# A change to a kernel

A Trainium2 kernel in raw Bass. Each change is traced through the code before it is run; then its result is given, and at the end why.

## The inputs

From the reference program:

~~~python
kernel_name = 'mk_adaln_ffn_d1_seqx_r2_412dc3'
~~~

The reference program's inputs, by name, type and shape:

~~~text
x: float32 [32, 128, 512]
itok_B_0_63: int32 [32]
L0_cond_W: float32 [64, 512, 512]
L0_cond_b: float32 [64, 512]
L0_ffn_w_gate: float32 [1536, 512]
L0_ffn_w_up: float32 [1536, 512]
L0_ffn_w_down: float32 [512, 1536]
~~~

## The kernel

This version passes the check below. Parts that the changes do not touch are left out, as marked.

~~~python
from contextlib import ExitStack
import concourse.bass as bass
from concourse import mybir
B, S, H = 32, 128, 512
CATS = 64
INNER = 1536
BLOCK = 32
P = 128
CHUNK = 512
CHUNKS = B * S // CHUNK
BPC = CHUNK // S
KH = H // P
NT = INNER // P
ROW = NT * CHUNK
PIECE_TILES = 3
PIECE = PIECE_TILES * CHUNK
Q = NT // PIECE_TILES
PIECES = Q * CHUNKS
WCOLS = INNER * H // P
WBLOCKS = WCOLS // BLOCK
TILE_BLOCKS = 512 // BLOCK
SLICES = 3
WSLICES = WCOLS // 512
BANKS = 6
PASS1 = (6, 5, 6, 5, 6, 6, 0, 0)
LEAD = 8
RING = 4
SPILLED = 19
KEPT = PIECES - SPILLED
AHEAD = 6
PASS2 = {5: (0, 0, 3, 4), 6: (4, 4, 4, 4), 7: (4, 4, 1, 0)}
MSLOTS = 4
ACT_MAG = 3
ACT_QMAX = 32767.0
W_QMAX = 7.0
TINY = 1e-12
ROUND = 1.5 * 2.0 ** 23
ROUND32 = ROUND * 32
RMAX = bass.bass_isa.ReduceOp.max
def adaln_ffn(nc, x, cats, cond_w, cond_b, w_gate, w_up, w_down, out):
    f32, f16, i16 = mybir.dt.float32, mybir.dt.float16, mybir.dt.int16
    i32, u16, bf16 = mybir.dt.int32, mybir.dt.uint16, mybir.dt.bfloat16
    ALU, ACT, AX = mybir.AluOpType, mybir.ActivationFunctionType, mybir.AxisListType
    gate_dram = nc.dram_tensor("gate_scratch", (PIECES, P, PIECE), f32, kind="Internal").ap()
    up_dram = nc.dram_tensor("up_scratch", (PIECES, P, PIECE), f32, kind="Internal").ap()
    prod_dram = nc.dram_tensor("product_scratch", (SPILLED, P, PIECE), f32, kind="Internal").ap()
    ctx = ExitStack()
    with ctx:
        arena = ctx.enter_context(nc.sbuf_tensor("arena", [P, 207 * 1024], mybir.dt.uint8))
        base = nc.sbuf_base - 207 * 1024
        def place(name, offset, shape, dt):
            return nc.alloc_sbuf_tensor_at(name, [P] + shape, dt, offset=base + offset)
        K = 1024
        wt_gate = place("wt_gate", 0, [2, KH, INNER], f16)
# ... lines 55 to 65 left out
        act_codes = place("act_codes", 0, [PIECES, PIECE], i16)
        wt_up = place("wt_up", 96 * K, [2, KH, INNER], f16)
        wt_down = place("wt_down", 120 * K, [2, NT, H], f16)
        w_ring = place("w_ring", 96 * K, [BPC, KH, H], f32)
        x_ring = place("x_ring", 128 * K, [BPC, H], f32)
        xt = place("xt", 136 * K, [2, KH, S], f32)
        R = 144 * K
        wf = place("wf", R, [WSLICES, 512], f32)
        ws = place("ws", R + 24 * K, [SLICES, 512], f32)
        wparts = place("wparts", R + 30 * K, [SLICES, 2, 512], f16)
        stage = place("stage", R + 36 * K, [2, PIECE_TILES, CHUNK], f32)
        gate_ring = place("gate_ring", R, [RING, PIECE], f32)
# ... lines 78 to 93 left out
        C = R + 56 * K
        wstep = place("wstep", C, [3, WBLOCKS], f32)
        wrecip = place("wrecip", C + 2304, [3, WBLOCKS], f32)
        ident32 = place("ident32", C + 4608, [P], f32)
        ident16 = place("ident16", C + 5120, [P], f16)
        bias = place("bias", C + 5376, [B, KH], f32)
        cat_f = place("cat_f", C + 5888, [B], f32)
# ... lines 101 to 107 left out
        NS = 48
# ... lines 109 to 111 left out
        def cond_chunk_at(i):
            last = isinstance(i, int) and i == CHUNKS - 1
            return cond_last[:, 0:1, :, :] if last else cond_head[:, bass.ds(i, 1), :, :]
        def xq_at(i, part):
            last = isinstance(i, int) and i == CHUNKS - 1
            return xq_last[:, 0:1, part, :, :] if last else xq_head[:, bass.ds(i, 1), part, :, :]
        def act_piece(n):
            return act_codes[:, bass.ds(n, 1), :].rearrange("p a n -> p (a n)")
        def gate_piece(j):
            return (j + LEAD) % PIECES
        def product_at(j):
            if j >= PIECES - RING:
                return gate_ring[:, j % RING, :]
            return prod_ring[:, j % RING, :] if j < SPILLED + RING else prod_kept[:, j - SPILLED - RING, :]
        def back_slot(k):
            return (k + RING) % AHEAD
        def up_slot(p):
            return (p + AHEAD - 1) % AHEAD
        def max_piece(k):
            return (k - 2) % PIECES if k < 2 else k if k < PIECES - 2 else k - PIECES + 2
        def up_again(q):
            return up_ring[:, up_slot(PIECES - 4 + q % 2), :]
        def gate_again(q):
            return (gate_odd if q % 2 else gate_even)[:, :]
        def o_slot(h, q):
            if h == 0:
                return o_even[:, q, :, :, :]
            return o_odd_head[:, q, :, :, :] if q < Q // 2 else o_odd_tail[:, q - Q // 2, :, :, :]
        def stored(n, side):
            return 16 * (PIECES // 2 * side + Q // 2 * (n // Q) + n % Q // 2 + 1)
        def mag_by_act(j):
            return j % ACT_MAG == 0
        def mags_to(j):
            return sum(mag_by_act(i) == mag_by_act(j) for i in range(j + 1))
        def due(count, at, of):
            return -(-(at + 1) * count // of) + -at * count // of
        names = iter(range(NS))
        def scalar_column():
            n = next(names)
            return scal[:, n:n + 1]
        psum = [ctx.enter_context(nc.psum_tensor(f"bank{n}", [P, CHUNK], f32)) for n in range(6)]
        wt_bank = ctx.enter_context(nc.psum_tensor("wt_bank", [P, 2, KH, P], f16))
        bias_bank = ctx.enter_context(nc.psum_tensor("bias_bank", [P, 512], f32))
        def down_bank(h, r):
            if h == 0:
                return psum[r][:, :]
            if r < 2:
                return psum[BPC + r][:, :]
            if r == 2:
                return wt_bank[:, :, :, :].rearrange("p h k n -> p (h k n)").bitcast(f32)
            return bias_bank[:, :]
        def sem(name):
            return ctx.enter_context(nc.semaphore(name))
        idx_in, bias_in, wgate_in, wup_in = sem("idx_in"), sem("bias_in"), sem("wgate_in"), sem("wup_in")
        w_in = [sem(f"w_in{n}") for n in range(BPC)]
        x_in = [sem(f"x_in{n}") for n in range(BPC)]
        consts, idents = sem("consts"), sem("idents")
        onehot_made, bias_summed, bias_ready = sem("onehot_made"), sem("bias_summed"), sem("bias_ready")
        x_turned, x_copied = sem("x_turned"), sem("x_copied")
        cond_done, cond_copied = sem("cond_done"), sem("cond_copied")
        w_scaled, w_rounded, w_stepped = sem("w_scaled"), sem("w_rounded"), sem("w_stepped")
        w_high, w_low, w_turned, wt_ready = sem("w_high"), sem("w_low"), sem("w_turned"), sem("wt_ready")
        wscale_ready = sem("wscale_ready")
        wblocks_maxed = sem("wblocks_maxed")
        wdown_tile_in, wdown_maxed = sem("wdown_tile_in"), sem("wdown_maxed")
        wdown_in = [sem(f"wdown_in{m}") for m in range(KH)]
        xcode_made, xhigh_made, xq_ready = sem("xcode_made"), sem("xhigh_made"), sem("xq_ready")
        tile_done, tile_copied, piece_maxed = sem("tile_done"), sem("tile_copied"), sem("piece_maxed")
        part_maxed = sem("part_maxed")
        stage_out = [sem(f"stage_out{n}") for n in range(2)]
        gate_in = [sem(f"gate_in{n}") for n in range(RING)]
        code_made, sig_made, sigq_made = sem("code_made"), sem("sig_made"), sem("sigq_made")
        neg_made, mag_vector, mag_scalar = sem("neg_made"), sem("mag_vector"), sem("mag_scalar")
        product_made = sem("product_made")
        product_out = [sem(f"product_out{n}") for n in range(RING)]
        back_in = [sem(f"back_in{n}") for n in range(AHEAD)]
        act_made = sem("act_made")
        up_in = [sem(f"up_in{n}") for n in range(AHEAD)]
        umag_made, max_used = sem("umag_made"), sem("max_used")
        up_again_in = [sem(f"up_again_in{n}") for n in range(2)]
# ... lines 192 to 212 left out
        R_X, R_GATE, R_ACT, R_UP, R_PROD = 1, 2, 3, 4, 5
# ... lines 214 to 218 left out
        def piece_rows(dram, n):
            return dram[bass.ds(n, 1), :, :].rearrange("a p n -> (a p) n")
        def held(eng, value):
            if not isinstance(value, int):
                eng.compute_val(value)
            return value
        block = ctx.enter_context(nc.Block())
        @block.sync
        def _(sp):
            def load_x_batch(i, r, first):
                b = BPC * i + r
                if not first:
                    turned = held(sp, b - BPC + 1)
                    sp.wait_ge(idx_in, 16)
                    sp.wait_ge(x_turned, turned)
                sp.dma_start(x_ring[:, r, :],
                             x_flat[bass.ds(b, 1), :, :].rearrange("a s d -> (a s) d")).then_inc(x_in[r], 16)
            def load_w_batch(i, r, first):
                b = BPC * i + r
                cat = sp.value_load(cat_id[0:1, bass.ds(b, 1)], min_val=0, max_val=CATS - 1)
                sp.wait_ge(idx_in, 16)
                if not first:
                    sp.wait_ge(cond_done, b - BPC + 1)
                sp.dma_start(w_ring[:, r, :, :],
                             cond_w[bass.ds(cat, 1), :, :].rearrange("a (k p) h -> p (a k) h", p=P))\
                    .then_inc(w_in[r], 16)
            sp.dma_start(cat_id[0:1, :], cats.rearrange("(a n) -> a n", a=1)).then_inc(idx_in, 16)
            load_x_batch(0, 0, True)
            sp.wait_ge(idx_in, 16)
            for r in range(BPC):
                load_w_batch(0, r, True)
                if r < BPC - 1:
                    load_x_batch(0, r + 1, True)
            def load_chunk(i, gate_part):
                for r in range(BPC):
                    load_x_batch(i, r, False)
                    load_w_batch(i, r, False)
                    if gate_part is not None and r % 2 == 1:
                        at = SLICES * (gate_part + r // 2)
                        sp.dma_start(wf[:, at:at + SLICES, :], wg_view[:, at:at + SLICES, :]).then_inc(wgate_in, 16)
            load_chunk(1, 0)
            load_chunk(2, 2)
            with sp.Fori(3, CHUNKS) as i:
                load_chunk(i, None)
            sp.wait_ge(w_stepped, WSLICES)
            sp.dma_start(wf[:, :, :], wu_view).then_inc(wup_in, 16)
            with sp.Fori(0, KH) as m:
                sp.wait_ge(idx_in, 16)
                sp.wait_ge(wdown_maxed, m + 1)
                sp.dma_start(wd_tile[:, :], wd_view[:, bass.ds(m, 1), :].rearrange("p a i -> p (a i)"))\
                    .then_inc(wdown_tile_in, 16)
            sp.wait_ge(w_stepped, 2 * WSLICES)
            for m in range(KH):
                sp.dma_start(wf_down[:, m, :], wd_view[:, m, :]).then_inc(wdown_in[m], 16)
            def load_gate(j):
                n = gate_piece(j)
                sp.wait_ge(stage_out[n % Q % 2], stored(n, 0))
                sp.dma_start(gate_ring[:, j % RING, :], piece_rows(gate_dram, n)).then_inc(gate_in[j % RING], 16)
            def store_product(j):
                sp.wait_ge(product_made, j + 1)
                sp.dma_start(piece_rows(prod_dram, j), prod_ring[:, j % RING, :]).then_inc(product_out[j % RING], 16)
            sp.wait_ge(w_scaled, 3 * WSLICES)
            for j in range(RING):
                load_gate(j)
# ... lines 283 to 302 left out
            def load_gate_again(n, q):
                sp.dma_start(gate_again(q), piece_rows(gate_dram, n)).then_inc(gate_again_in[q % 2], 16)
            def load_again(n, q):
                sp.dma_start(up_again(q), piece_rows(up_dram, n)).then_inc(up_again_in[q % 2], 16)
                load_gate_again(n, q)
            def load_x(b, r):
                sp.dma_start(x_res[:, r % 2, :], x_flat[bass.ds(b, 1), :, :].rearrange("a s d -> (a s) d"))\
                    .then_inc(xres_in[r % 2], 16)
            for n in range(2):
# ... lines 312 to 321 left out
            for n in range(Q + 1, 2 * Q + 1):
                sp.wait_ge(ucode_made, n + 1)
                sp.wait_ge(sgn_made, n + 1)
                load_again(n + 2, n)
            def finish_chunk(i, pairs_left, last):
                for r in range(BPC):
                    if r < pairs_left:
# ... lines 329 to 335 left out
                    sp.wait_ge(y_made, made)
                    sp.dma_start(out[bass.ds(BPC * i + r, 1), :, :].rearrange("a s h -> (a s) h"),
                                 y_out[:, r % 2, :]).then_inc(y_out_done[r % 2], 16)
                    if not last or r < 2:
                        load_x(BPC * i + r + 2, r)
            with sp.Fori(0, CHUNKS - 3) as i:
                finish_chunk(i, BPC, False)
            finish_chunk(CHUNKS - 3, 1, False)
            finish_chunk(CHUNKS - 2, 0, False)
            finish_chunk(CHUNKS - 1, 0, True)
            for r in range(2):
                sp.wait_ge(y_out_done[r], 16 * B // 2)
        @block.gpsimd
        def _(pool):
            nc.gpsimd.iota(part_i[:, :], pattern=[[0, 1]], base=0, channel_multiplier=1).then_inc(consts, 1)
            nc.gpsimd.memset(ident32[:, :], 0.0).then_inc(idents, 1)
            nc.gpsimd.memset(ident16[:, :], 0.0).then_inc(idents, 1)
            pool.wait_ge(idents, 2)
            for ident in (ident32, ident16):
                nc.gpsimd.affine_select(out=ident[:, :], in_=ident[:, :], compare_op=ALU.not_equal, fill=1.0,
                                        base=0, pattern=[[-1, P]], channel_multiplier=1).then_inc(idents, 1)
            def over_partitions(which):
                pool.wait_ge(part_max, which + 1)
                nc.gpsimd.partition_all_reduce(am[which], pm[which], P, RMAX).then_inc(all_max, 1)
            for which in range(PROD + 1):
                over_partitions(which)
        @block.scalar
        def _(act):
            act.dma_start(cat_row[0:CATS, :], cats.rearrange("(a n) -> a n", a=1).to_broadcast([CATS, B]))\
                .then_inc(bias_in, 16)
            act.dma_start(bias_rows[0:CATS, :], cond_b).then_inc(bias_in, 16)
            def copy_xt(i, r, first):
                b = BPC * i + r
                act.wait_ge(x_turned, b + 1)
                if not first or r >= 2:
                    act.wait_ge(cond_done, b - 1)
                nc.scalar.activation(xt[:, r % 2, :, :], psum[4 + r % 2][:, :].rearrange("p (k s) -> p k s", k=KH),
                                     ACT.Copy).then_inc(x_copied, 1)
            def high_part(w, it, j, first):
                n = WSLICES * w + SLICES * it + j
                act.wait_ge(w_stepped, n + 1)
                if not first:
                    act.wait_ge(w_turned, n - SLICES + 1)
                nc.scalar.activation(wparts[:, j, 0, :], ws[:, j, :], ACT.Copy, scale=w_mul[w])\
                    .then_inc(w_high, 1)
            def copy_wt(w, it, j):
                n = WSLICES * w + SLICES * it + j
                act.wait_ge(w_turned, n + 1)
                if w < 2:
                    dst = (wt_gate, wt_up)[w][:, :, :, bass.ds((SLICES * it + j) * P, P)]
                else:
                    dst = wt_down[:, :, 4 * j:4 * j + 4, bass.ds(it * P, P)]
                nc.scalar.activation(dst, wt_bank[:, :, :, :], ACT.Copy).then_inc(wt_ready, 1)
            def cond_chunk(i, first, weights, first_slice=False):
                for r in range(BPC):
                    copy_xt(i, r, first)
                    if weights and r == 0 and not first_slice:
                        copy_wt(0, i - 5, SLICES - 1)
                    if weights and r >= 1:
                        high_part(0, i - 4, r - 1, first_slice)
                    if weights and r >= 2:
                        copy_wt(0, i - 4, r - 2)
            cond_chunk(0, True, False)
            with act.Fori(1, 4) as i:
                cond_chunk(i, False, False)
            act.wait_ge(wscale_ready, 1)
            cond_chunk(4, False, True, True)
            with act.Fori(5, CHUNKS) as i:
                cond_chunk(i, False, True)
            copy_wt(0, KH - 1, SLICES - 1)
            def copy_tile(i, n, first, dram, side):
                q, t = n // PIECE_TILES, NT * i + n
                done = 16 * (Q // 2) * i + 16 * (q // 2)
                if n % PIECE_TILES == 0 and (not first or q >= 2):
                    act.wait_ge(stage_out[q % 2], done)
                    act.wait_ge(piece_maxed, Q * i + q - 1)
                act.wait_ge(tile_done, t + 1)
                nc.scalar.activation(stage[:, q % 2, n % PIECE_TILES, :], psum[n % BANKS][:, :], ACT.Copy)\
                    .then_inc(tile_copied, 1)
                if n % PIECE_TILES == PIECE_TILES - 1:
                    act.wait_ge(tile_copied, t + 1)
                    act.dma_start(piece_rows(dram, Q * i + q - side * PIECES),
                                  stage[:, q % 2, :, :].rearrange("p t c -> p (t c)")).then_inc(stage_out[q % 2], 16)
            def gate_chunk(i, first, w, late):
                it = i if w == 1 else i - 4
                for n in range(NT):
                    copy_tile(i, n, first, gate_dram, 0)
                    if late:
                        if n == 7:
                            act.wait_ge(wscale_ready, w + 1)
                        if 7 <= n < 7 + SLICES:
                            high_part(w, it, n - 7, False)
                        if n >= NT - SLICES:
                            copy_wt(w, it, n - NT + SLICES)
                    else:
                        if n % 4 == 1:
                            high_part(w, it, n // 4, False)
                        if n % 4 == 3:
                            copy_wt(w, it, n // 4)
            gate_chunk(0, True, 1, True)
            with act.Fori(1, 4) as i:
                gate_chunk(i, False, 1, False)
            gate_chunk(4, False, 2, True)
            with act.Fori(5, CHUNKS) as i:
                gate_chunk(i, False, 2, False)
            def gate_code(j):
                act.wait_ge(scale_ready, R_GATE)
                act.wait_ge(gate_in[j % RING], 16 * (j // RING) + 16)
                if j >= 2:
                    act.wait_ge(sig_made, j - 1)
                    act.wait_ge(mag_scalar if mag_by_act(j - 2) else mag_vector, mags_to(j - 2))
                nc.scalar.activation(code[:, j % 2, :], gate_ring[:, j % RING, :], ACT.Copy, scale=k_g)\
                    .then_inc(code_made, 1)
            def sigmoid(j):
                act.wait_ge(code_made, j + 1)
                if j >= 2:
                    act.wait_ge(sigq_made, j - 1)
                nc.scalar.activation(sig[:, j % 2, :], code[:, j % 2, :], ACT.Sigmoid, scale=s_g)\
                    .then_inc(sig_made, 1)
            def code_magnitude(j):
                act.wait_ge(code_made, j + 1)
                if j >= 2:
                    act.wait_ge(product_made, j - 1)
                nc.scalar.activation(cmag[:, j % 2, :], code[:, j % 2, :], ACT.Abs).then_inc(mag_scalar, 1)
            j = 0
            for c in range(CHUNKS):
                for n in range(NT):
                    copy_tile(CHUNKS + c, n, False, up_dram, 1)
                    if j < PIECES and due(PASS1[c], n, NT):
                        if j == 0:
                            gate_code(0)
                        if j + 1 < PIECES:
                            gate_code(j + 1)
                        sigmoid(j)
                        if mag_by_act(j):
                            code_magnitude(j)
                        j += 1
            assert j == PIECES
            def up_magnitude(k):
                if k < 2:
                    src = stage[:, k, :, :].rearrange("p t c -> p (t c)")
                else:
                    act.wait_ge(up_in[up_slot(k - 2)], 16 * ((k - 2) // AHEAD) + 16)
                    src = up_ring[:, up_slot(k - 2), :]
                if k >= MSLOTS:
                    act.wait_ge(max_used, k - MSLOTS + 1)
                nc.scalar.activation(umag[:, k % MSLOTS, :], src, ACT.Abs, scale=k_u).then_inc(umag_made, 1)
            act.wait_ge(scale_ready, R_UP)
            for k in range(PIECES):
                up_magnitude(k)
            def up_codes(i, first):
                for q in range(Q):
                    act.wait_ge(gate_again_in[q % 2], 32 * i + (16 if q < 2 else 32))
                    if not first or q >= 2:
                        act.wait_ge(signed_made, Q * i + q - 1)
                    nc.scalar.activation(sgn[:, q % 2, :], gate_again(q), ACT.Sign).then_inc(sgn_made, 1)
                    if not first or q >= 2:
                        act.wait_ge(up_again_in[q % 2], 32 * i + (0 if q < 2 else 16))
                    if not first or q >= 2:
                        act.wait_ge(o_ready, Q * i + q - 1)
                    nc.scalar.activation(ocode[:, q % 2, :], up_again(q), ACT.Copy, scale=k_u)\
                        .then_inc(ucode_made, 1)
            act.wait_ge(umag_made, PIECES)
            up_codes(0, True)
            with act.Fori(1, CHUNKS) as i:
                up_codes(i, False)
        @block.tensor
        def _(pe):
            pe.wait_ge(idents, 4)
            def turn_x(i, r, first):
                b = BPC * i + r
                pe.wait_ge(x_in[r], 16 * i + 16)
                if not first or r >= 2:
                    pe.wait_ge(x_copied, b - 1)
                for k in range(KH):
                    mm = nc.tensor.transpose(psum[4 + r % 2][:, k * S:(k + 1) * S],
                                             x_ring[:, r, k * P:(k + 1) * P], ident32[:, :])
                mm.then_inc(x_turned, 1)
            def cond_matmul(i, r, first):
                b = BPC * i + r
                pe.wait_ge(x_copied, b + 1)
                pe.wait_ge(w_in[r], 16 * i + 16)
                if not first:
                    pe.wait_ge(cond_copied, b - BPC + 1)
                for m in range(KH):
                    for k in range(KH):
                        mm = nc.tensor.matmul(psum[r][:, m * S:(m + 1) * S], w_ring[:, r, k, m * P:(m + 1) * P],
                                              xt[:, r % 2, k, :], start=(k == 0), stop=(k == KH - 1))
                mm.then_inc(cond_done, 1)
            def turn_w(w, it, j, first):
                n = WSLICES * w + SLICES * it + j
                pe.wait_ge(w_low, n + 1)
                if not first:
                    pe.wait_ge(wt_ready, n)
                for h in range(2):
                    for k in range(4):
                        mm = nc.tensor.transpose(wt_bank[:, h, k, :], wparts[:, j, h, k * P:(k + 1) * P], ident16[:, :])
                mm.then_inc(w_turned, 1)
            def cond_chunk(i, first, last, weights):
                for r in range(BPC):
                    if r < BPC - 1:
                        turn_x(i, r + 1, first)
                    elif not last:
                        turn_x(i + 1, 0, False)
                    cond_matmul(i, r, first)
                    if weights and r >= 1:
                        turn_w(0, i - 4, r - 1, isinstance(i, int) and i == 4 and r == 1)
            turn_x(0, 0, True)
            pe.wait_ge(onehot_made, 1)
            for m in range(KH):
                mm = nc.tensor.matmul(bias_bank[:, m * B:(m + 1) * B], bias_rows[0:CATS, m * P:(m + 1) * P],
                                      onehot[0:CATS, :], start=True, stop=True)
            mm.then_inc(bias_summed, 1)
            cond_chunk(0, True, False, False)
            with pe.Fori(1, 4) as i:
                cond_chunk(i, False, False, False)
            cond_chunk(4, False, False, True)
            with pe.Fori(5, CHUNKS - 1) as i:
                cond_chunk(i, False, False, True)
            cond_chunk(CHUNKS - 1, False, True, True)
            def tile_matmul(i, c, n, wt, first):
                t = NT * i + n
                if not first or n >= BANKS:
                    pe.wait_ge(tile_copied, t - BANKS + 1)
                bank = psum[n % BANKS]
                for k in range(KH):
                    if first and n == 0:
                        pe.wait_ge(xq_ready, k + 1)
                    w_hi, w_lo = (wt[:, h, k, n * P:(n + 1) * P] for h in range(2))
                    x_hi, x_lo = (xq_at(c, h)[:, :, k, :].rearrange("p a s -> p (a s)") for h in range(2))
                    nc.tensor.matmul(bank[:, :], w_hi, x_hi, start=(k == 0), stop=False)
                    nc.tensor.matmul(bank[:, :], w_hi, x_lo, start=False, stop=False)
                    mm = nc.tensor.matmul(bank[:, :], w_lo, x_hi, start=False, stop=(k == KH - 1))
                mm.then_inc(tile_done, 1)
            def gate_chunk(i, w, late):
                it = i if w == 1 else i - 4
                first = isinstance(i, int) and i == 0
                if not first:
                    pe.wait_ge(xq_ready, KH + i)
                for n in range(NT):
                    tile_matmul(i, i, n, wt_gate, first)
                    if late and n >= NT - SLICES:
                        turn_w(w, it, n - NT + SLICES, False)
                    if not late and n % 4 == 3:
                        turn_w(w, it, n // 4, False)
            pe.wait_ge(wt_ready, WSLICES)
            gate_chunk(0, 1, True)
            with pe.Fori(1, 4) as i:
                gate_chunk(i, 1, False)
            gate_chunk(4, 2, True)
            with pe.Fori(5, CHUNKS - 1) as i:
                gate_chunk(i, 2, False)
            gate_chunk(CHUNKS - 1, 2, False)
            with pe.Fori(0, CHUNKS - 1) as i:
                for n in range(NT):
                    tile_matmul(CHUNKS + i, i, n, wt_up, False)
            for n in range(NT):
                tile_matmul(2 * CHUNKS - 1, CHUNKS - 1, n, wt_up, False)
            def down_tile(h, q, r, t):
                k, bank = PIECE_TILES * q + t, down_bank(h, r)
                o_hi, o_lo = (o_slot(h, q)[:, part, t, r * P:(r + 1) * P] for part in range(2))
                nc.tensor.matmul(bank, o_hi, wt_down[:, 0, k, :], start=(k == 0), stop=False)
                nc.tensor.matmul(bank, o_hi, wt_down[:, 1, k, :], start=False, stop=False)
                return nc.tensor.matmul(bank, o_lo, wt_down[:, 0, k, :], start=False, stop=(k == NT - 1))
            def first_piece():
                for t in range(PIECE_TILES):
                    if t < PIECE_TILES - 1:
                        pe.wait_ge(third_ready, t + 1)
                    else:
                        pe.wait_ge(o_ready, 1)
                    for r in range(BPC):
                        mm = down_tile(0, 0, r, t)
                mm.then_inc(piece_used, 1)
            def down_quarter(i, h, q, first):
                pe.wait_ge(o_ready, Q * i + q + 1)
                for r in range(BPC):
                    if q == 0 and not first:
                        pe.wait_ge(y_made, BPC * (i - 2) + r + 1)
                    for t in range(PIECE_TILES):
                        mm = down_tile(h, q, r, t)
                    if q == Q - 1:
                        mm.then_inc(out_done, 1)
                if q < Q - 1:
                    mm.then_inc(piece_used, 1)
            pe.wait_ge(tile_copied, 2 * NT * CHUNKS)
            for h in range(2):
                for q in range(Q):
                    if h == 0 and q == 0:
                        first_piece()
                    else:
                        down_quarter(h, h, q, True)
            with pe.Fori(1, CHUNKS // 2) as pair:
                for h in range(2):
                    for q in range(Q):
                        down_quarter(2 * pair + h, h, q, False)
        @block.vector
        def _(dve):
            steps = [0]
            def link(ins):
                steps[0] += 1
                ins.then_inc(scalar_step, 1)
                dve.wait_ge(scalar_step, steps[0])
            V = nc.vector
# ... lines 639 to 644 left out
            def weight_steps(w, which):
                link(V.tensor_scalar(wstep[:, w, :], wstep[:, w, :], 1.0 / W_QMAX, TINY, ALU.mult, ALU.max))
                link(V.reciprocal(wrecip[:, w, :], wstep[:, w, :]))
                V.tensor_reduce(pm[which], wstep[:, w, :], AX.X, ALU.max).then_inc(part_max, 1)
            def weight_scale(w, which):
                dve.wait_ge(all_max, which + 1)
                mul_i, div_i, e_i = (a.bitcast(i32) for a in (w_mul[w], w_div[w], tmp[1]))
                link(V.tensor_scalar(tmp[0], am[which], W_QMAX, None, ALU.mult))
                link(V.tensor_scalar(e_i, tmp[0].bitcast(i32), 23, None, ALU.logical_shift_right))
                link(V.tensor_scalar(tmp[2].bitcast(i32), e_i, -1.0, 268.0, ALU.mult, ALU.add))
                link(V.tensor_scalar(mul_i, tmp[2].bitcast(i32), 23, None, ALU.logical_shift_left))
                link(V.tensor_scalar(tmp[2].bitcast(i32), e_i, 14.0, None, ALU.subtract))
                steps[0] += 1
                V.tensor_scalar(div_i, tmp[2].bitcast(i32), 23, None, ALU.logical_shift_left).then_inc(scalar_step, 1)
                dve.wait_ge(scalar_step, steps[0])
                V.tensor_copy(tmp[0], am[which]).then_inc(wscale_ready, 1)
            def blocks(a, w, it, j):
                at = (SLICES * it + j) * TILE_BLOCKS
                return a[:, w, bass.ds(at, TILE_BLOCKS)].unsqueeze(2).to_broadcast([P, TILE_BLOCKS, BLOCK])
            def quantise_slice(w, it, j):
                n = WSLICES * w + SLICES * it + j
                src = wf[:, bass.ds(SLICES * it + j, 1), :].rearrange("p a (g e) -> p (a g) e", e=BLOCK)
                dst = ws[:, j, :].rearrange("p (g e) -> p g e", e=BLOCK)
                V.tensor_tensor(dst, src, blocks(wrecip, w, it, j), ALU.mult).then_inc(w_scaled, 1)
                dve.wait_ge(w_scaled, n + 1)
                V.tensor_scalar(ws[:, j, :], ws[:, j, :], ROUND, ROUND, ALU.add, ALU.subtract).then_inc(w_rounded, 1)
                dve.wait_ge(w_rounded, n + 1)
                V.tensor_tensor(dst, dst, blocks(wstep, w, it, j), ALU.mult).then_inc(w_stepped, 1)
            def low_part(w, it, j):
                n = WSLICES * w + SLICES * it + j
                dve.wait_ge(w_high, n + 1)
                V.scalar_tensor_tensor(out=wparts[:, j, 1, :], in0=ws[:, j, :], scalar=w_mul[w], in1=wparts[:, j, 0, :],
                                       op0=ALU.mult, op1=ALU.subtract).then_inc(w_low, 1)
            def add_bias(i, r):
                b = BPC * i + r
                dve.wait_ge(cond_done, b + 1)
                V.tensor_tensor(cond_chunk_at(i)[:, :, :, r * S:(r + 1) * S].rearrange("p a k s -> p (a k) s"),
                                psum[r][:, :].rearrange("p (k s) -> p k s", k=KH),
                                bias[:, bass.ds(b, 1), :].rearrange("p a k -> p (a k)").unsqueeze(2).to_broadcast([P, KH, S]),
                                ALU.add).then_inc(cond_copied, 1)
            def cond_chunk(i, weights, between=None):
                for r in range(BPC):
                    if weights and r < SLICES:
                        quantise_slice(0, i - 4, r)
                    if weights and r >= 1:
                        low_part(0, i - 4, r - 1)
                    add_bias(i, r)
                    if between:
                        between(r)
                dve.wait_ge(cond_copied, BPC * i + BPC)
                V.tensor_reduce(cond_max[:, bass.ds(i, 1)],
                                cond_chunk_at(i).rearrange("p a k s -> p (a k s)"),
                                AX.X, ALU.max, apply_absolute_value=True)
            dve.wait_ge(bias_summed, 1)
            link(V.tensor_copy(bias[:, :, :], bias_bank[:, 0:KH * B].rearrange("p (k b) -> p b k", k=KH)))
            cond_chunk(0, False)
            def gate_blocks(m):
                dve.wait_ge(wgate_in, 16 * m + 16)
                part = WBLOCKS // KH
                V.tensor_reduce(wstep[:, 0, m * part:(m + 1) * part],
                                wf[:, SLICES * m:SLICES * (m + 1), :].rearrange("p n (g e) -> p (n g) e", e=BLOCK),
                                AX.X, ALU.max, apply_absolute_value=True).then_inc(wblocks_maxed, 1)
            def after_chunk_3(r):
                if r == 0:
                    gate_blocks(3)
                if r == 1:
                    dve.wait_ge(wblocks_maxed, KH)
                    weight_steps(0, WG)
                if r == 3:
                    weight_scale(0, WG)
            cond_chunk(1, False, lambda r: gate_blocks(0) if r == 3 else None)
            cond_chunk(2, False, lambda r: gate_blocks(r // 2 + 1) if r % 2 == 1 else None)
            cond_chunk(3, False, after_chunk_3)
            with dve.Fori(4, CHUNKS - 1) as i:
                cond_chunk(i, True)
            def last_max(r):
                if r >= BPC - 2:
                    dve.wait_ge(cond_copied, B - BPC + r + 1)
                    old = (BPC - 1) * S
                    cols = slice(0, old) if r == BPC - 2 else slice(old, CHUNK)
                    at = CHUNKS - 1 if r == BPC - 2 else CHUNKS
                    link(V.tensor_reduce(cond_max[:, at:at + 1], cond_last[:, 0, :, cols], AX.XY, ALU.max,
                                         apply_absolute_value=True))
            for r in range(BPC):
                if r < SLICES:
                    quantise_slice(0, CHUNKS - 5, r)
                if r >= 1:
# ... lines 732 to 738 left out
            def split_codes(i, k=None):
                ks = slice(0, KH) if k is None else slice(k, k + 1)
                code = xcode[:, ks.start * CHUNK:ks.stop * CHUNK]
                count = KH + i if k is None else k + 1
                high, low = (xq_at(i, h)[:, :, ks, :].rearrange("p a k s -> p (a k s)") for h in range(2))
                V.tensor_scalar(high, code, ROUND32, ROUND32, ALU.add, ALU.subtract).then_inc(xhigh_made, 1)
                dve.wait_ge(xhigh_made, count)
                V.tensor_tensor(low, code, high, ALU.subtract).then_inc(xq_ready, 1)
                dve.wait_ge(xq_ready, count)
            def x_codes(i):
                whole = cond_chunk_at(i).rearrange("p a k s -> p (a k s)")
                V.tensor_scalar(xcode[:, :], whole, k_x, None, ALU.mult).then_inc(xcode_made, 1)
                dve.wait_ge(xcode_made, i + 1)
                split_codes(i)
            def piece_max(i, q, side):
                dve.wait_ge(tile_copied, NT * (CHUNKS * side + i) + PIECE_TILES * (q + 1))
                V.tensor_reduce(tile_max[:, side, bass.ds(Q * i + q, 1)], stage[:, q % 2, :, :].rearrange("p t c -> p (t c)"),
                                AX.X, ALU.max, apply_absolute_value=True).then_inc(piece_maxed, 1)
            def last_piece_max(side):
                for n, (a, b) in enumerate(((0, PIECE_TILES - 1), (PIECE_TILES - 1, PIECE_TILES))):
                    dve.wait_ge(tile_copied, NT * CHUNKS * (side + 1) - PIECE_TILES + b)
                    V.tensor_reduce(tile_max[:, side, PIECES - 1 + n:PIECES + n],
                                    stage[:, 1, a:b, :].rearrange("p t c -> p (t c)"),
                                    AX.X, ALU.max, apply_absolute_value=True)\
                        .then_inc(piece_maxed if n else part_maxed, 1)
            def down_blocks(i):
                dve.wait_ge(wdown_tile_in, 16 * i + 16)
                V.tensor_reduce(wstep[:, 2, bass.ds(i * (WBLOCKS // KH), WBLOCKS // KH)],
                                wd_tile[:, :].rearrange("p (g e) -> p g e", e=BLOCK),
                                AX.X, ALU.max, apply_absolute_value=True).then_inc(wdown_maxed, 1)
            def gate_chunk(i, w):
                it = i if w == 1 else i - 4
                last = isinstance(i, int) and i == CHUNKS - 1
                if not last:
                    x_codes(i + 1)
                for q in range(Q):
                    if q < SLICES:
                        quantise_slice(w, it, q)
                        low_part(w, it, q)
                    if last and q == Q - 1:
                        last_piece_max(0)
                    else:
                        piece_max(i, q, 0)
                if w == 1:
                    down_blocks(i)
# ... lines 784 to 822 left out
            def step_from_max(which, values, unit, step, factor, meanwhile=None):
                V.tensor_reduce(pm[which], values, AX.X, ALU.max).then_inc(part_max, 1)
                if meanwhile:
                    meanwhile()
                dve.wait_ge(all_max, which + 1)
                link(V.tensor_scalar(tmp[0], am[which], unit, 1.0 / ACT_QMAX, ALU.mult, ALU.mult))
                link(V.tensor_scalar(step, tmp[0], TINY, None, ALU.max))
                link(V.reciprocal(tmp[1], step))
                V.tensor_scalar(factor, tmp[1], unit, None, ALU.mult).then_inc(scale_ready, 1)
# ... lines 832 to 839 left out
            def code_magnitude(j):
                dve.wait_ge(code_made, j + 1)
                if j >= 2:
                    dve.wait_ge(product_made, j - 1)
                V.tensor_scalar(cmag[:, j % 2, :], code[:, j % 2, :], -1.0, None, ALU.mult).then_inc(neg_made, 1)
                dve.wait_ge(neg_made, mags_to(j))
                V.tensor_tensor(cmag[:, j % 2, :], code[:, j % 2, :], cmag[:, j % 2, :], ALU.max).then_inc(mag_vector, 1)
            def max_step(j):
# ... lines 848 to 858 left out
                if SPILLED + RING <= j < PIECES - RING:
                    at = j - SPILLED - RING
                    dve.wait_ge(tile_done, NT * (CHUNKS + -(-(6 * at + 6) // 8)))
                V.tensor_tensor_reduce(product_at(j), cmag[:, j % 2, :], sigq[:, :], 1.0, 0.0, ALU.mult, ALU.max,
                                       p_max[:, j:j + 1]).then_inc(product_made, 1)
            def act_step(m):
                n = gate_piece((SPILLED + m) % PIECES)
                used = -(-(3 * (n + 1) - 24) // 8)
                if used > 0 and 3 * n < 80:
                    dve.wait_ge(tile_done, NT * (CHUNKS + min(used, CHUNKS - 1)))
                if m >= RING:
                    dve.wait_ge(act_made, m - 2)
# ... lines 871 to 907 left out
            def product_max(k):
                dve.wait_ge(umag_made, k + 1)
                if k >= 2:
                    dve.wait_ge(max_used, k - 1)
                V.tensor_tensor_reduce(junk[:, k % 2, :], act_piece(max_piece(k)), umag[:, k % MSLOTS, :], 1.0, 0.0,
                                       ALU.mult, ALU.max, o_max[:, k:k + 1]).then_inc(max_used, 1)
# ... lines 914 to 917 left out
            def signed_up(i, q):
                dve.wait_ge(ucode_made, Q * i + q + 1)
                dve.wait_ge(sgn_made, Q * i + q + 1)
                V.tensor_tensor(ocode[:, q % 2, :], ocode[:, q % 2, :], sgn[:, q % 2, :], ALU.mult).then_inc(signed_made, 1)
            step_from_max(PROD, o_max[:, :], c_o, s_o, k_o, lambda: signed_up(0, 0))
            dve.wait_ge(scale_ready, R_PROD)
            def first_codes():
                dve.wait_ge(signed_made, 1)
                for t in range(PIECE_TILES):
                    cols, last = slice(t * CHUNK, (t + 1) * CHUNK), t == PIECE_TILES - 1
                    high, low = (o_slot(0, 0)[:, part, t, :] for part in range(2))
                    V.scalar_tensor_tensor(out=ocode[:, 0, cols], in0=act_codes[:, 0, cols], scalar=k_o,
                                           in1=ocode[:, 0, cols], op0=ALU.mult, op1=ALU.mult)\
                        .then_inc(prod_used if last else third_coded, 1)
                    dve.wait_ge(prod_used if last else third_coded, 1 if last else t + 1)
                    V.tensor_scalar(high, ocode[:, 0, cols], ROUND32, ROUND32, ALU.add, ALU.subtract)\
                        .then_inc(ohigh_made if last else third_high, 1)
                    dve.wait_ge(ohigh_made if last else third_high, 1 if last else t + 1)
                    V.tensor_tensor(low, ocode[:, 0, cols], high, ALU.subtract)\
                        .then_inc(o_ready if last else third_ready, 1)
                signed_up(0, 1)
                V.tensor_scalar(k_y, s_o, w_div[2], None, ALU.mult).then_inc(ky_made, 1)
            def product_codes(i, q, h, first, last=False):
                n = Q * i + q
                high, low = (o_slot(h, q)[:, part, :, :].rearrange("p t c -> p (t c)") for part in range(2))
# ... lines 943 to 956 left out
            def finish_tile(i, r, h, first):
                dve.wait_ge(out_done, BPC * i + r + 1)
                dve.wait_ge(xres_in[r % 2], 32 * i + (16 if r < 2 else 32))
                if not first or r >= 2:
                    dve.wait_ge(y_out_done[r % 2], 32 * i + (0 if r < 2 else 16))
                V.scalar_tensor_tensor(out=y_out[:, r % 2, :], in0=down_bank(h, r), scalar=k_y, in1=x_res[:, r % 2, :],
                                       op0=ALU.mult, op1=ALU.add).then_inc(y_made, 1)
# ... lines 964 to 969 left out
            dve.wait_ge(ky_made, 1)
            def down_pair(pair, first, last):
                for h in range(2):
                    i = 2 * pair + h
                    for q in range(Q):
                        product_codes(i, q, h, False, last and h == 1)
                        finish_tile(i - 2, q, h, first and h == 0)
# ... lines 977 to 983 left out
_INS = ['x', 'itok_B_0_63', 'L0_cond_W', 'L0_cond_b', 'L0_ffn_w_gate', 'L0_ffn_w_up', 'L0_ffn_w_down']
_OUTS = [((B, S, H), 'float32')]
def kernel(**inputs):
# ... lines 987 to 992 left out
    for name in _INS:
        a = _np.ascontiguousarray(inputs[name])
        arrays[f"in_{name}_dram"] = a
        args.append(nc.dram_tensor(f"in_{name}_dram", a.shape, _mybir.dt.from_np(a.dtype), kind="ExternalInput").ap())
    for i, (shape, dtype) in enumerate(_OUTS):
        dt = _mybir.dt.from_np(_np.dtype(dtype))
        args.append(nc.dram_tensor(f"out_{i}_dram", shape, dt, kind="ExternalOutput").ap())
# ... lines 1000 to 1004 left out
~~~

## The check

Each version is built for the chip and then run in the instruction-level simulator with its race detector on. The run must end, and the outputs must be finite and agree with the reference within bounds. A version can fail by a data race, a semaphore race, a deadlock, NaN or inf, wrong values, a read of memory that it has not written, or a refusal by the build. The simulator fills memory that was never written with NaN and refuses most reads of bytes that still belong to an earlier tile.

## Change 1, to the kernel above

~~~diff
--- before.py
+++ after.py
@@ -170,7 +170,8 @@
         x_turned, x_copied = sem("x_turned"), sem("x_copied")
         cond_done, cond_copied = sem("cond_done"), sem("cond_copied")
         w_scaled, w_rounded, w_stepped = sem("w_scaled"), sem("w_rounded"), sem("w_stepped")
-        w_high, w_low, w_turned, wt_ready = sem("w_high"), sem("w_low"), sem("w_turned"), sem("wt_ready")
+        w_high, w_low = sem("w_high"), sem("w_low")
+        wt_ready = [sem(f"wt_ready{n}") for n in range(SLICES)]
         wscale_ready = sem("wscale_ready")
         wblocks_maxed = sem("wblocks_maxed")
         wdown_tile_in, wdown_maxed = sem("wdown_tile_in"), sem("wdown_maxed")
@@ -375,34 +376,35 @@
                 n = WSLICES * w + SLICES * it + j
                 act.wait_ge(w_stepped, n + 1)
                 if not first:
-                    act.wait_ge(w_turned, n - SLICES + 1)
+                    act.wait_ge(wt_ready[j], 32 * (KH * w + it))
                 nc.scalar.activation(wparts[:, j, 0, :], ws[:, j, :], ACT.Copy, scale=w_mul[w])\
                     .then_inc(w_high, 1)
-            def copy_wt(w, it, j):
+            def turn_wt(w, it, j):
                 n = WSLICES * w + SLICES * it + j
-                act.wait_ge(w_turned, n + 1)
-                if w < 2:
-                    dst = (wt_gate, wt_up)[w][:, :, :, bass.ds((SLICES * it + j) * P, P)]
-                else:
-                    dst = wt_down[:, :, 4 * j:4 * j + 4, bass.ds(it * P, P)]
-                nc.scalar.activation(dst, wt_bank[:, :, :, :], ACT.Copy).then_inc(wt_ready, 1)
+                act.wait_ge(w_low, n + 1)
+                for h in range(2):
+                    if w < 2:
+                        dst = (wt_gate, wt_up)[w][:, h, :, bass.ds((SLICES * it + j) * P, P)]
+                    else:
+                        dst = wt_down[:, h, 4 * j:4 * j + 4, bass.ds(it * P, P)]
+                    act.dma_start(dst, wparts[:, j, h, :], transpose=True).then_inc(wt_ready[j], 16)
             def cond_chunk(i, first, weights, first_slice=False):
                 for r in range(BPC):
                     copy_xt(i, r, first)
                     if weights and r == 0 and not first_slice:
-                        copy_wt(0, i - 5, SLICES - 1)
+                        turn_wt(0, i - 5, SLICES - 1)
                     if weights and r >= 1:
                         high_part(0, i - 4, r - 1, first_slice)
                     if weights and r >= 2:
-                        copy_wt(0, i - 4, r - 2)
+                        turn_wt(0, i - 4, r - 2)
             cond_chunk(0, True, False)
             with act.Fori(1, 4) as i:
                 cond_chunk(i, False, False)
             act.wait_ge(wscale_ready, 1)
             cond_chunk(4, False, True, True)
-            with act.Fori(5, CHUNKS) as i:
+            for i in range(5, CHUNKS):
                 cond_chunk(i, False, True)
-            copy_wt(0, KH - 1, SLICES - 1)
+            turn_wt(0, KH - 1, SLICES - 1)
             def copy_tile(i, n, first, dram, side):
                 q, t = n // PIECE_TILES, NT * i + n
                 done = 16 * (Q // 2) * i + 16 * (q // 2)
@@ -426,17 +428,17 @@
                         if 7 <= n < 7 + SLICES:
                             high_part(w, it, n - 7, False)
                         if n >= NT - SLICES:
-                            copy_wt(w, it, n - NT + SLICES)
+                            turn_wt(w, it, n - NT + SLICES)
                     else:
                         if n % 4 == 1:
                             high_part(w, it, n // 4, False)
                         if n % 4 == 3:
-                            copy_wt(w, it, n // 4)
+                            turn_wt(w, it, n // 4)
             gate_chunk(0, True, 1, True)
-            with act.Fori(1, 4) as i:
+            for i in range(1, 4):
                 gate_chunk(i, False, 1, False)
             gate_chunk(4, False, 2, True)
-            with act.Fori(5, CHUNKS) as i:
+            for i in range(5, CHUNKS):
                 gate_chunk(i, False, 2, False)
             def gate_code(j):
                 act.wait_ge(scale_ready, R_GATE)
@@ -463,6 +465,8 @@
                     copy_tile(CHUNKS + c, n, False, up_dram, 1)
                     if j < PIECES and due(PASS1[c], n, NT):
                         if j == 0:
+                            for w_slot in range(SLICES):
+                                act.wait_ge(wt_ready[w_slot], 96 * KH)
                             gate_code(0)
                         if j + 1 < PIECES:
                             gate_code(j + 1)
@@ -522,37 +526,23 @@
                         mm = nc.tensor.matmul(psum[r][:, m * S:(m + 1) * S], w_ring[:, r, k, m * P:(m + 1) * P],
                                               xt[:, r % 2, k, :], start=(k == 0), stop=(k == KH - 1))
                 mm.then_inc(cond_done, 1)
-            def turn_w(w, it, j, first):
-                n = WSLICES * w + SLICES * it + j
-                pe.wait_ge(w_low, n + 1)
-                if not first:
-                    pe.wait_ge(wt_ready, n)
-                for h in range(2):
-                    for k in range(4):
-                        mm = nc.tensor.transpose(wt_bank[:, h, k, :], wparts[:, j, h, k * P:(k + 1) * P], ident16[:, :])
-                mm.then_inc(w_turned, 1)
-            def cond_chunk(i, first, last, weights):
+            def cond_chunk(i, first, last):
                 for r in range(BPC):
                     if r < BPC - 1:
                         turn_x(i, r + 1, first)
                     elif not last:
                         turn_x(i + 1, 0, False)
                     cond_matmul(i, r, first)
-                    if weights and r >= 1:
-                        turn_w(0, i - 4, r - 1, isinstance(i, int) and i == 4 and r == 1)
             turn_x(0, 0, True)
             pe.wait_ge(onehot_made, 1)
             for m in range(KH):
                 mm = nc.tensor.matmul(bias_bank[:, m * B:(m + 1) * B], bias_rows[0:CATS, m * P:(m + 1) * P],
                                       onehot[0:CATS, :], start=True, stop=True)
             mm.then_inc(bias_summed, 1)
-            cond_chunk(0, True, False, False)
-            with pe.Fori(1, 4) as i:
-                cond_chunk(i, False, False, False)
-            cond_chunk(4, False, False, True)
-            with pe.Fori(5, CHUNKS - 1) as i:
-                cond_chunk(i, False, False, True)
-            cond_chunk(CHUNKS - 1, False, True, True)
+            cond_chunk(0, True, False)
+            with pe.Fori(1, CHUNKS - 1) as i:
+                cond_chunk(i, False, False)
+            cond_chunk(CHUNKS - 1, False, True)
             def tile_matmul(i, c, n, wt, first):
                 t = NT * i + n
                 if not first or n >= BANKS:
@@ -567,25 +557,20 @@
                     nc.tensor.matmul(bank[:, :], w_hi, x_lo, start=False, stop=False)
                     mm = nc.tensor.matmul(bank[:, :], w_lo, x_hi, start=False, stop=(k == KH - 1))
                 mm.then_inc(tile_done, 1)
-            def gate_chunk(i, w, late):
-                it = i if w == 1 else i - 4
+            def gate_chunk(i):
                 first = isinstance(i, int) and i == 0
                 if not first:
                     pe.wait_ge(xq_ready, KH + i)
                 for n in range(NT):
                     tile_matmul(i, i, n, wt_gate, first)
-                    if late and n >= NT - SLICES:
-                        turn_w(w, it, n - NT + SLICES, False)
-                    if not late and n % 4 == 3:
-                        turn_w(w, it, n // 4, False)
-            pe.wait_ge(wt_ready, WSLICES)
-            gate_chunk(0, 1, True)
-            with pe.Fori(1, 4) as i:
-                gate_chunk(i, 1, False)
-            gate_chunk(4, 2, True)
-            with pe.Fori(5, CHUNKS - 1) as i:
-                gate_chunk(i, 2, False)
-            gate_chunk(CHUNKS - 1, 2, False)
+            for j in range(SLICES):
+                pe.wait_ge(wt_ready[j], 32 * KH)
+            gate_chunk(0)
+            with pe.Fori(1, CHUNKS - 1) as i:
+                gate_chunk(i)
+            gate_chunk(CHUNKS - 1)
+            for j in range(SLICES):
+                pe.wait_ge(wt_ready[j], 64 * KH)
             with pe.Fori(0, CHUNKS - 1) as i:
                 for n in range(NT):
                     tile_matmul(CHUNKS + i, i, n, wt_up, False)
@@ -617,6 +602,8 @@
                         mm.then_inc(out_done, 1)
                 if q < Q - 1:
                     mm.then_inc(piece_used, 1)
+            for j in range(SLICES):
+                pe.wait_ge(wt_ready[j], 96 * KH)
             pe.wait_ge(tile_copied, 2 * NT * CHUNKS)
             for h in range(2):
                 for q in range(Q):
~~~

### Trace

1. Hunks in order.
 - Semaphores: `w_turned` and the single `wt_ready` become `wt_ready[0..2]`, one per `wparts` slot.
 - Scalar `high_part`: the wait moves from `w_turned` to `wt_ready[j] >= 32 * (KH * w + it)`.
 - `copy_wt` becomes `turn_wt`: a wait on `w_low`, then two `transpose=True` DMAs from `wparts[:, j, h, :]` into `wt_gate`, `wt_up` or `wt_down`, +16 each.
 - Two scalar `Fori` loops over `cond_chunk`/`gate_chunk` iterations 5..7, and one over 1..3, become Python loops.
 - Before `gate_code(0)`: three waits at `96 * KH`.
 - Tensor: `turn_w` goes, loops merge, and waits at `32 * KH`, `64 * KH` and `96 * KH` are added.

2. Is the DMA legal? The issuer is the scalar queue, which the Trainium skill's DMA page allows for transposes. The data is f16, two bytes. Source and destination are SBUF, with 128 partitions, a multiple of 16. `wparts` slots start at multiples of 1024 bytes from `R + 30 * K`; destination column blocks are `P * 2 = 256` bytes, so 32-byte alignment holds. No cast or accumulate is asked for.

3. Does the layout match? The old code put `wparts[:, j, h, k*P:(k+1)*P]` transposed at `wt_bank[:, h, k, :]`, so element (p, k, n) was `wparts[n, j, h, k*128 + p]`. The new output is `[128, 4, 128]` from an input `[128, 512]`. The transposed input has 512 rows of 128; block k of 128 rows on plane k gives the same formula. The Trainium skill does not say how a three-dimensional output is matched to a two-dimensional input. A builder that wants equal ranks would refuse it, and this cannot be closed from the lines. For `w == 2`, `4 * j:4 * j + 4` is also four planes of 128 columns, at `it * P`, the old destination.

4. Slot reuse, first trips. At i=4 `first_slice` is True: r=1 runs `high_part(0,0,0)` with no wait; r=2 runs `high_part(0,0,1)`, `turn_wt(0,0,0)`; r=3 runs `high_part(0,0,2)`, `turn_wt(0,0,1)`. At i=5, r=0 issues `turn_wt(0,0,2)`; r=1 waits `wt_ready[0] >= 32`. Exactly two transfers of 16 have been issued there, so 32 means both landed and both have finished reading.

5. Middle trip: `high_part(1,1,0)` waits `32 * 5 = 160`. Turns issued on slot 0: four for w=0 and one for w=1, total 160. Last trip: (2,3,j) waits `32 * 11 = 352`, with eleven turns issued. The final total is 384, equal to `96 * KH`. No wait has a partial increment of a later turn to fill it, since each slot's next turn comes after that full wait on the same engine.

6. Is `wparts[:, j, 1, :]` overwritten under a running DMA? `low_part` waits `w_high >= n + 1`, and that increment comes from the activation behind the full-count wait. Both halves are therefore free.

7. Does the DMA read finished data? `act.wait_ge(w_low, n + 1)` covers the low half, and since `low_part` itself waited `w_high >= n + 1`, it covers the high half as well. The increment is attached to the producing instruction.

8. Removed tensor ordering: `wt_up` starts at 96K and lies over `w_ring` (96K to 128K). Formerly `w_turned` put writes behind the condition matmuls. Now the first `turn_wt(1,0,0)` comes at n=9 of `gate_chunk(0)`, after `act.wait_ge(tile_done, t + 1)` with t=9. Matmuls complete in program order, so all condition matmuls have ended. `wt_down` (120K to 144K), over `w_ring`, `x_ring` and `xt`, begins in chunk 4, later still; the loads into those rings were themselves waited on by tensor through `w_in` and `x_in`.

9. `wt_gate` at 0: does tensor read before arrival? The waits `wt_ready[j] >= 32 * KH = 128` stand before `gate_chunk(0)`, and w=0 has four turns per slot. The last one, `turn_wt(0, KH - 1, 2)`, is issued before the scalar gate chunk. At `64 * KH = 256`, w=2 increments may already be present, but `high_part(2,0,j)` required 256 before any was issued. Before the down tiles, 384 covers `wt_down`. `act_codes`, over `wt_gate`, is written in the up pass, after vector's `tile_copied` waits of the gate pass; `act_step` is partly left out.

10. Who overwrites `wparts` next, at R+30K to R+36K? `gate_ring` covers only R to R+24K. The other placements are left out. The scalar waits at 384 precede `gate_code(0)`; `due(6, 0, 12)` is 1, so they fall at c=0, n=0, before `code_made`. Printed vector users of `code` and `cmag` wait on `code_made`, so they inherit the order. Whether `late_chunk` writes there earlier is not shown.

11. Deadlock? In the condition part, scalar step r=2 waits `w_low` for slice 0; vector step r=1 produces it and needs only `high_part` of slice 0, issued at scalar r=1. In a normal gate chunk the turn at n=3 waits slice 0, which vector makes before `piece_max(i, 0, 0)`. The turn at n=7 waits slice 1, which needs the `high_part` at n=5 and three copied tiles. The turn at n=11 needs slice 2, after `piece_max(i, 1, 0)` with six tiles copied. In late chunks `high_part` is at n=7, 8, 9 and turns at 9, 10, 11: slice 0 needs six tiles and n=7; slice 1 needs nine tiles and n=8; slice 2 needs nine tiles and n=9. No cycle; tensor waits on nothing that waits on its removed transposes.

12. Transpose hazards: the skill's warning concerns two transposing streams. Only the scalar queue transposes in the printed lines, so both halves and different slots belong to one stream. Plain loads and stage stores beside it are allowed, and no remote writes appear.

13. PSUM: `wt_bank` is now untouched until `down_bank(1, 2)`, whose first matmul has `start=(k == 0)` and so overwrites. `tile_matmul` in banks 4 and 5 follows `x_copied` waits in `cond_matmul`; banks 0 to 3 follow `xq_ready`, which vector gives after `add_bias`. Dropping `turn_w` loses neither order.

14. Unrolled loops: `copy_tile` receives plain integers; for i=5, q=2, `done = 16*2*5 + 16 = 176`, the same arithmetic. `first` is passed False as before. Transpose addresses are now constants. The merged tensor loop 1..6 has the same bodies and counts; chunk 7 stays separate for `xq_last`. `ident16` is simply unused. No printed line still names `w_turned`.

15. Weighing: counts, reuse, overlay and progress all close. The riskiest new access is the DMA read of `wparts` against the next `high_part`, closed by `act.wait_ge(wt_ready[j], 32 * (KH * w + it))`. What remains is the builder's treatment of the three-dimensional transposed output and the unseen placements. The forecast is a pass, with a refusal by the build as the main alternative.

Verdict before the run: it passes the check (chance of passing: 75 in 100).

### Result

The version passed the check. It also gave the right result on a Trainium2 chip.

## Why change 1 passed

A near version failed with a semaphore race:

~~~text
SemaphoreRace: Activation (I-1112) waits for semaphore $126 wt_ready >= 32, which can be met by Activation (I-1048) (incremented it to 16), Activation (I-1049) (incremented it to 32) and also by Activation (I-1087) (incremented it to 80), Activation (I-1094) (incremented it to 96): on hardware the wait may pass after either.
~~~

From that version to this one (the hunks that bear on the fault; 5 others are left out):

~~~diff
--- before.py
+++ after.py
@@ -171,5 +171,6 @@
         cond_done, cond_copied = sem("cond_done"), sem("cond_copied")
         w_scaled, w_rounded, w_stepped = sem("w_scaled"), sem("w_rounded"), sem("w_stepped")
-        w_high, w_low, wt_ready = sem("w_high"), sem("w_low"), sem("wt_ready")
+        w_high, w_low = sem("w_high"), sem("w_low")
+        wt_ready = [sem(f"wt_ready{n}") for n in range(SLICES)]
         wscale_ready = sem("wscale_ready")
         wblocks_maxed = sem("wblocks_maxed")
@@ -376,5 +377,5 @@
                 act.wait_ge(w_stepped, n + 1)
                 if not first:
-                    act.wait_ge(wt_ready, 32 * (n - SLICES + 1))
+                    act.wait_ge(wt_ready[j], 32 * (KH * w + it))
                 nc.scalar.activation(wparts[:, j, 0, :], ws[:, j, :], ACT.Copy, scale=w_mul[w])\
                     .then_inc(w_high, 1)
@@ -387,5 +388,5 @@
                     else:
                         dst = wt_down[:, h, 4 * j:4 * j + 4, bass.ds(it * P, P)]
-                    act.dma_start(dst, wparts[:, j, h, :], transpose=True).then_inc(wt_ready, 16)
+                    act.dma_start(dst, wparts[:, j, h, :], transpose=True).then_inc(wt_ready[j], 16)
             def cond_chunk(i, first, weights, first_slice=False):
                 for r in range(BPC):
~~~

The easiest place to break is the reuse of a `wparts` slot by `high_part` while the slot's two transposing DMAs may still be reading.

In the near version all slots raised one `wt_ready`, and `high_part` waited for `32 * (n - SLICES + 1)`. For slice n=3 that is 32. By then slices 0, 1 and 2 had been issued: six DMAs, 96 in all. The message names I-1048 and I-1049, likely slice 0's pair, and I-1087 and I-1094, which reach 80 and 96 and so are likely slice 2's. The wait could pass on a later slice's increments with slot 0 still being read.

Here `.then_inc(wt_ready[j], 16)` counts one slot, and `act.wait_ge(wt_ready[j], 32 * (KH * w + it))` asks for everything issued on it so far: 32, then 160 at (1,1), and 352 at (2,3). The next pair on that slot is issued behind this wait on the same engine, so no later increment can help to meet it. The tensor waits for 128 and 256 are protected the same way; 384 is the final total.

The rule is in the message and in the Trainium skill's DMA page: issue order is not completion order, and DMAs in flight that share a semaphore can fill each other's count.

The trace in hindsight. The forecast was right. Steps 4 and 5 decided it: two transfers per slot before the first wait (32), five turns before 160, eleven before 352, twelve giving 384. Recounted, these hold, as do 176 in step 14, `due(6, 0, 12)` equal to 1 in step 10, and the n=9 start in step 8.

Step 3 left open whether the builder takes a three-dimensional transposed output; the pass and the right result on the chip settle that it does, with the expected layout. Steps 9 and 10 rested partly on what is not printed: part of `act_step`, a `late_chunk` that no printed line names, and the other placements; the check reported no race there.

To carry over. When compute-engine increments are replaced by DMA completions, check for each wait that every increment it does not count is ordered after the wait or after the increments it counts; with several slots in flight, a count shared between slots may not say which slot's DMAs have finished.
